# Reworking the output tail: ELU and layer-norm application moved to the Scalar engine, attention normalisation to the Vector engine

A Trainium2 kernel in raw Bass, reviewed for correctness before it was run.

## The reference

~~~python
import numpy as np
import jax
import jax.numpy as jnp
def _softmax(x, axis=-1):
    return jax.nn.softmax(x, axis=axis)
def _gelu(x):
    return jax.nn.gelu(x, approximate=True)
def _silu(x):
    return jax.nn.silu(x)
def _sigmoid(x):
    return jax.nn.sigmoid(x)
def _layernorm(x, axis=-1, eps=1e-05):
    m = jnp.mean(x, axis=axis, keepdims=True)
    v = jnp.var(x, axis=axis, keepdims=True)
    return (x - m) / jnp.sqrt(v + eps)
def _scatter_add(tgt, idx, src, axis=0):
    return tgt.at[idx].add(src)
def _segment_sum(src, seg, n):
    return jax.ops.segment_sum(src, seg, n)
kernel_name = 'mk_adj_resnorm_d1_adj_r2_b3974e'
def setup_inputs(seed: int=0):
    np.random.seed(seed)
    _w = jnp.asarray
    def _rec_inputs():
        import jax
        import jax.numpy as jnp
        _gk = jax.random.key(seed)
        x = -0.0002928 + 1 * jax.random.normal(jax.random.fold_in(_gk, 1), (2048, 512), jnp.float32)
        _w = (1.0 + jnp.arange(2048, dtype=jnp.float32)) ** (-0.5)
        _w = _w / _w.mean()
        _pij = jnp.clip(0.00195312 * _w[:, None] * _w[None, :], 0.0, 1.0)
        _a = jax.random.uniform(jax.random.fold_in(_gk, 2), (2048, 2048)) < _pij
        _af = _a.astype(jnp.float32)
        adj = _af
        return (x, adj)
    x, adj = _rec_inputs()
    def _L0_gnn_setup():
        import jax, jax.numpy as jnp
        import numpy as np
        N = 2048
        D_IN = 512
        H = 16
        DH = D_IN // H
        ALPHA = 0.2
        MASK_VAL = -65500.0
        key = jax.random.key(seed)
        ks = jax.random.split(key, 7)
        x = jax.random.normal(ks[0], (N, D_IN), dtype=jnp.float32)
        adj = jax.random.randint(ks[1], (N, N), 0, 2).astype(jnp.float32)
        s = 1.0 / np.sqrt(D_IN)
        W_seq = jax.random.normal(ks[2], (D_IN, D_IN), dtype=jnp.float32) * s
        a1 = jax.random.normal(ks[3], (DH,), dtype=jnp.float32) / np.sqrt(DH)
        a2 = jax.random.normal(ks[4], (DH,), dtype=jnp.float32) / np.sqrt(DH)
        W_out = jax.random.normal(ks[5], (D_IN, D_IN), dtype=jnp.float32) * s
        b_out = jax.random.normal(ks[6], (D_IN,), dtype=jnp.float32) * 0.01
        return {'x': x, 'adj': adj, 'W_seq': W_seq, 'a1': a1, 'a2': a2, 'W_out': W_out, 'b_out': b_out}
    _L0_gnn_all = _L0_gnn_setup()
    _L0_gnn_in = {k: v for k, v in _L0_gnn_all.items() if k in ('W_seq', 'a1', 'a2', 'W_out', 'b_out')}
    del _L0_gnn_all
    return {'x': x, 'adj': adj, 'L0_gnn_W_seq': _L0_gnn_in['W_seq'], 'L0_gnn_a1': _L0_gnn_in['a1'], 'L0_gnn_a2': _L0_gnn_in['a2'], 'L0_gnn_W_out': _L0_gnn_in['W_out'], 'L0_gnn_b_out': _L0_gnn_in['b_out']}
def reference(x, adj, L0_gnn_W_seq, L0_gnn_a1, L0_gnn_a2, L0_gnn_W_out, L0_gnn_b_out):
    import jax
    import jax.numpy as jnp
    def _L0_gnn_ref(x, adj, W_seq, a1, a2, W_out, b_out):
        import jax, jax.numpy as jnp
        import numpy as np
        N = 2048
        D_IN = 512
        H = 16
        DH = D_IN // H
        ALPHA = 0.2
        MASK_VAL = -65500.0
        seq = (x @ W_seq).reshape(N, H, DH)
        score1 = jnp.einsum('nhd,d->hn', seq, a1)
        score2 = jnp.einsum('nhd,d->hn', seq, a2)
        scores = score1[:, :, None] + score2[:, None, :]
        scores = jax.nn.leaky_relu(scores, negative_slope=ALPHA)
        scores = scores + (1.0 - adj)[None, :, :] * MASK_VAL
        attn = jax.nn.softmax(scores, axis=-1)
        hidden = jnp.einsum('hij,jhd->ihd', attn, seq).reshape(N, D_IN)
        hidden = hidden @ W_out + b_out
        return jax.nn.elu(hidden)
    x = _layernorm(x + _L0_gnn_ref(x, adj, L0_gnn_W_seq, L0_gnn_a1, L0_gnn_a2, L0_gnn_W_out, L0_gnn_b_out), axis=-1)
    return x
_drawn_inputs = setup_inputs
def setup_inputs(seed=0):
    import zlib
    import numpy as np
    out = dict(_drawn_inputs(seed))
    spreads = {}
    factors = {'L0_gnn_b_out': 7.183}
    for name, (base, spread) in spreads.items():
        noise = np.random.default_rng([zlib.crc32(name.encode()), seed]).standard_normal(out[name].shape)
        drawn = base * np.exp(spread * noise) if base else spread * noise
        out[name] = jnp.asarray(drawn.astype(out[name].dtype))
    for name, factor in factors.items():
        out[name] = (out[name] * factor).astype(out[name].dtype)
    return out
~~~

## The kernel before

This version passed the check below.

~~~python
from contextlib import ExitStack
import concourse.bass as bass
from concourse import mybir
F32 = mybir.dt.float32
F16 = mybir.dt.float16
U32 = mybir.dt.uint32
I8 = mybir.dt.int8
F8 = mybir.dt.float8e4
ALU = mybir.AluOpType
ACT = mybir.ActivationFunctionType
AX = mybir.AxisListType
P = 128
N, D, H, DH = 2048, 512, 16, 32
NT = N // P
KT = D // P
SLOPE = 0.2
EPS = 1e-5
HW = DH + 1
VW = 2 * HW
LO = (2.0 ** 11, 1.0)
TOP = 2.0 ** 13
TINY = 2.0 ** -100
EDGE = 56.0
BASE = 64.0
RING = NT
GRP = 4
GROUPS = H // GRP
ITB = 3
BANKS = -(-NT // ITB)
FULL = NT // ITB * ITB
XS, STAGE = 6, 4
FIVE, SIX, SEVEN = (1, 4, 7, 10, 13), (1, 4, 6, 9, 11, 14), (1, 3, 6, 8, 10, 12, 14)
DVE_TILES = (SIX, SIX, SEVEN, SEVEN, SIX, SIX, SIX, FIVE, SIX, SIX, SIX, FIVE, SIX, SEVEN, SEVEN, SEVEN)
TURNS = ((), (), (0,), (1,), (2,), (3,), (4, 5), (6, 7)) + tuple((t,) for t in range(8, NT))
MID, MID_AT = (0,) + (2,) * (H - 1), 7
ROUNDS = (4, 4, 4, 4, 4, 4, 4, 4, 4, 4, 4, 4, 5, 5, 6, 0)
SPLITS = ((1, 2, 3), (4,), (5,), (6,), (7,), (8,), (9,), (10,), (11,), (12,), (13,), (14,), (15,), (), (), ())
SUMS_AT = (None, 1) + (4,) * (H - 2)
VALUES_AT = ((0, 5, 10),) + ((1,),) * (H - 1)
HIGH_AT = ((3, 8, 13),) + ((6,),) * (H - 1)
LOW_AT = ((5, 10, 14),) + ((9,),) * (H - 1)
ADJ_SUMS_AT = 6
FINISH_AT = (11, 12, 13)
LAST = 6
def round_range(h):
    first = sum(ROUNDS[:h])
    return range(first, first + ROUNDS[h])
def dve_count(h, jt):
    return sum(len(DVE_TILES[k]) for k in range(h)) + sum(j in DVE_TILES[h] for j in range(jt + 1))
def act_count(h, jt):
    return NT * h + jt + 1 - dve_count(h, jt)
def gat_kernel(nc, x, adj, W_seq, a1, a2, W_out, b_out, out):
    with ExitStack() as ctx:
        def sb(name, shape, dt):
            return ctx.enter_context(nc.sbuf_tensor(name, shape, dt))
        def sem(name):
            return ctx.enter_context(nc.semaphore(name))
        adj8 = sb("adj8", [P, NT, N], I8)
        Vp = sb("Vp", [P, H, NT, 2, VW], F16)
        acc = sb("acc", [P, NT, H * HW], F32)
        abc = sb("abc", [P, 2, N], F32)
        tring = sb("tring", [P, RING, N], I8)
        low = sb("low", [P, NT, VW], F32)
        cab = sb("cab", [P, GRP, NT, VW], F32)
        ab = sb("ab", [P, NT, 2 * H], F32)
        Es = sb("Es", [P, NT, 2, H], F32)
        xp = sb("xp", [P, NT, 2, HW], F32)
        vsc = sb("vsc", [P, H], F32)
        seq = acc[:].rearrange("p t (h c) -> p t h c", c=HW)
        rows = abc[:].rearrange("p r n -> p (r n)")
        xs = rows[:, 0:XS * D].rearrange("p (r n) -> p r n", r=XS)
        xT = rows[:, XS * D:(XS + 2) * D].rearrange("p (r n) -> p r n", r=2)
        aT = abc[0:H, 1, :]
        half = D // 2
        WC = half + H
        flat = Vp[:].rearrange("p h t s c -> p (h t s c)")
        HV = NT * 2 * VW
        stage = flat[:, 0:2 * STAGE * N].bitcast(F32).rearrange("p (r n) -> p r n", r=STAGE)
        Wx = flat[:, 12 * HV:].bitcast(F32)[:, 0:2 * KT * WC].rearrange("p (k s c) -> p k s c", k=KT, s=2)
        early = flat[:, 14 * HV + 256:15 * HV].bitcast(F32)
        nbs = early[:, 0:NT * H].rearrange("p (t h) -> p t h", t=NT)
        misc = early[:, NT * H:]
        ones, mx, diag, mcol = misc[:, 0:P], misc[:, 128:160], misc[:, 160:192], misc[:, 192:193]
        Mb, vinv = misc[:, 196:196 + 2 * H], misc[:, 228:228 + H]
        idf = misc[:, 372:372 + P]
        E = tring[:, NT - 1, :].bitcast(F32).rearrange("p (t s h) -> p t s h", t=NT, s=2)
        mxc = misc[:, 244:244 + 8 * H].rearrange("p (c k) -> p c k", c=4)
        idh = flat[:, 15 * HV:15 * HV + P]
        deg = flat[:, 15 * HV + P:15 * HV + P + 4].bitcast(F32)
        noedge = flat[:, 15 * HV + P + 4:15 * HV + P + 8].bitcast(I8)
        a12 = adj8[:, 0, 0:8 * DH].bitcast(F32)
        wtmp = [acc[:, (2 + r) * KT:(3 + r) * KT, 0:D].rearrange("p k (h d) -> p k h d", h=H) for r in range(2)]
        Wo_sb = abc[:, 0, :].rearrange("p (k n) -> p k n", k=KT)
        free = flat.bitcast(F32)
        def pair(k):
            return free[:, 2 * k * D:2 * (k + 1) * D].rearrange("p (r n) -> p r n", r=2)
        xr, hT, zt, et, yt, ot = (pair(k) for k in range(6))
        HID = 4
        hid = free[:, 18 * D:(18 + HID) * D].rearrange("p (r n) -> p r n", r=HID)
        bout = free[:, 14 * D:15 * D]
        rden = free[:, 15 * D:15 * D + NT * H].rearrange("p (t h) -> p t h", t=NT)
        stats = free[:, 16 * D:16 * D + 12].rearrange("p (r c) -> p r c", r=2)
        mv = free[:, 16 * D + 12:16 * D + 16].rearrange("p (r c) -> p r c", r=2)
        rstd = free[:, 16 * D + 16:16 * D + 18]
        idl = free[:, 17 * D:17 * D + P]
        mhalf = free[:, 16 * D + 18:16 * D + 19]
        sums = ctx.enter_context(nc.psum_tensor("sums", [P, BANKS, 512], F32))
        bank = [sums[:, k, :] for k in range(BANKS)]
        bank += [ctx.enter_context(nc.psum_tensor(f"bank{k}", [P, 512], F32))[:] for k in range(BANKS, 8)]
        turned_a = (bank[0], bank[1], bank[2], bank[4])
        scratch = nc.dram_tensor("a_rows", [H, N], F32, kind="Internal")
        w_loaded, a12_loaded = [sem(f"w_loaded{k}") for k in range(KT)], sem("a12_loaded")
        x_loaded = [sem(f"x_loaded{r}") for r in range(XS)]
        adj_loaded = [sem(f"adj_loaded{r}") for r in range(STAGE)]
        ident0, ident, ident_l = sem("ident0"), sem("ident"), sem("ident_l")
        wa_prod, wa_ready = [sem("wa_prod1"), sem("wa_prod2")], sem("wa_ready")
        x_turned, x_copied, seq_made, ab_copied, seq_copied = (
            sem(s) for s in ("x_turned", "x_copied", "seq_made", "ab_copied", "seq_copied"))
        adj_cast, noedge_set, adj_fixed, adj_turned = (sem(s) for s in ("adj_cast", "noedge_set", "adj_fixed", "adj_turned"))
        adj_ready = [sem("adj_ready0"), sem("adj_ready1")]
        a_turned, a_copied, row0_spread, row0_copied = (sem(s) for s in ("a_turned", "a_copied", "row0_spread", "row0_copied"))
        a_stored = [sem(f"a_stored{c}") for c in range(4)]
        ones_set, mx_part, mx_ready, mx_turned, mcol_ready, diag_ready, mx_spread, Mb_ready = (
            sem(s) for s in ("ones_set", "mx_part", "mx_ready", "mx_turned", "mcol_ready", "diag_ready", "mx_spread", "Mb_ready"))
        e_in, e_out, r_sum, r_in, r_out = (sem(s) for s in ("e_in", "e_out", "r_sum", "r_in", "r_out"))
        vsc_step, scales_set, e_scaled = sem("vsc_step"), sem("scales_set"), sem("e_scaled")
        xp_made, high_made, v_ready = sem("xp_made"), sem("high_made"), sem("v_ready")
        abc_loaded = [sem("abc_loaded0"), sem("abc_loaded1")]
        above, u_ready, t_ready, t_free = sem("above"), sem("u_ready"), sem("t_ready"), sem("t_free")
        bank0_done, low_copied, joined = sem("bank0_done"), sem("low_copied"), sem("joined")
        adj_done, adj_copied, fin_step = sem("adj_done"), sem("adj_copied"), sem("fin_step")
        wo_loaded, bout_loaded = sem("wo_loaded"), sem("bout_loaded")
        xr_loaded = [sem("xr_loaded0"), sem("xr_loaded1")]
        stored = [sem("stored0"), sem("stored1")]
        den_inv, rden_ready, mhalf_set = sem("den_inv"), sem("rden_ready"), sem("mhalf_set")
        hid_ready, h_turned, h_copied, z_made = (sem(s) for s in ("hid_ready", "h_turned", "h_copied", "z_made"))
        z_ready, zmin_ready, e_ready, elu_ready, y_ready = (sem(s) for s in ("z_ready", "zmin_ready", "e_ready", "elu_ready", "y_ready"))
        stats_ready, mv_ready, v_eps, rstd_ready, out_ready = (sem(s) for s in ("stats_ready", "mv_ready", "v_eps", "rstd_ready", "out_ready"))
        block = ctx.enter_context(nc.Block())
        x_n = x.rearrange("(q p s) d -> q s p d", p=P, s=2)
        out_n = out.rearrange("(q p s) d -> q s p d", p=P, s=2)
        adj_n = adj.rearrange("(q p s) n -> q s p n", p=P, s=2)
        def x_t(t):
            return x_n[t // 2, t % 2]
        def slot(jt):
            return tring[:, jt, :]
        def slot_free(eng, h, jt):
            if h > 0:
                eng.wait_ge(t_free, NT * (h - 1) + jt + 1)
            else:
                eng.wait_ge(adj_turned, NT)
        def row(h):
            return abc[:, h % 2, :]
        def row_loaded(eng, h):
            if h == 0:
                eng.wait_ge(row0_copied, 4)
            else:
                eng.wait_ge(abc_loaded[h % 2], 16 * ((h + 1) // 2))
        @block.sync
        def _(sp):
            def load_x(t):
                if t >= XS:
                    sp.wait_ge(x_turned, t - XS + 1)
                sp.dma_start(xs[:, t % XS, :], x_t(t)).then_inc(x_loaded[t % XS], 16)
            def load_adj(t):
                if t >= STAGE:
                    sp.wait_ge(adj_cast, t - STAGE + 1)
                sp.dma_start(stage[:, t % STAGE, :], adj_n[t // 2, t % 2]).then_inc(adj_loaded[t % STAGE], 16)
            load_x(0)
            for k in range(KT):
                sp.dma_start(Wx[:, k, :, 0:half], W_seq[k * P:(k + 1) * P, :].rearrange("p (s c) -> p s c", s=2)).then_inc(w_loaded[k], 16)
            for t in range(1, XS - 2):
                load_x(t)
            for t in range(NT):
                load_adj(t)
                if t + XS - 2 < NT:
                    load_x(t + XS - 2)
            for c in range(4):
                sp.wait_ge(a_copied, c + 1)
                sp.dma_start(scratch[:, c * 512:(c + 1) * 512], aT[:, c * 512:(c + 1) * 512]).then_inc(a_stored[c], 16)
            for c in range(4):
                sp.wait_ge(a_stored[c], 16)
            sp.wait_ge(row0_spread, 4)
            for h in range(1, H):
                if h == 1:
                    sp.wait_ge(seq_made, NT)
                if h >= 2:
                    sp.wait_ge(t_ready, NT * (h - 1))
                sp.dma_start(row(h), scratch[h:h + 1, :].partition_broadcast(P)).then_inc(abc_loaded[h % 2], 16)
            sp.wait_ge(t_ready, NT * (H - 1))
            sp.dma_start(Wo_sb, W_out.rearrange("(k p) n -> p k n", p=P)).then_inc(wo_loaded, 16)
            sp.wait_ge(t_free, NT * (H - 2))
            sp.dma_start(bout, b_out.rearrange("(o d) -> o d", o=1).partition_broadcast(P)).then_inc(bout_loaded, 16)
            for i in range(NT + 2):
                r = i % 2
                if i < NT:
                    if i >= 2:
                        sp.wait_ge(y_ready, i - 1)
                    sp.dma_start(xr[:, r, :], x_t(i)).then_inc(xr_loaded[r], 16)
                if i >= 2:
                    sp.wait_ge(out_ready, i - 1)
                    sp.dma_start(out_n[(i - 2) // 2, i % 2], ot[:, r, :]).then_inc(stored[r], 16)
            for q in range(2):
                sp.wait_ge(stored[q], 16 * NT // 2)
        @block.tensor
        def _(pe):
            pe.wait_ge(ident, 2)
            def turn_x(t):
                r = t % 2
                pe.wait_ge(x_loaded[t % XS], 16 * (t // XS + 1))
                if t >= 2:
                    pe.wait_ge(x_copied, t - 1)
                for k in range(KT):
                    mm = pe.transpose(bank[r][:, k * P:(k + 1) * P], xs[:, t % XS, k * P:(k + 1) * P], idf)
                mm.then_inc(x_turned, 1)
            def project(t, columns=slice(0, WC)):
                r = t % 2
                if columns.start == 0:
                    pe.wait_ge(x_copied, t + 1)
                    if t >= 2:
                        pe.wait_ge(seq_copied, t - 1)
                for k in range(KT):
                    if t == 0 and columns.start == 0:
                        pe.wait_ge(w_loaded[k], 16)
                    if t == 0 and columns.start > 0:
                        pe.wait_ge(wa_ready, 2 * k + 2)
                    for s in range(2):
                        mm = pe.matmul(bank[2 + 2 * s + r][:, columns], xT[:, r, k * P:(k + 1) * P], Wx[:, k, s, columns],
                                       start=(k == 0 and columns.start == 0), stop=(k == KT - 1), skip_group_check=(t < 2))
                if columns.stop == WC:
                    mm.then_inc(seq_made, 1)
            def turn_adj(it):
                r = it % 2
                pe.wait_ge(adj_fixed, it + 1)
                if it >= 2:
                    pe.wait_ge(adj_ready[r], it // 2)
                for q in range(NT // 2):
                    mm = pe.transpose(bank[6 + r].bitcast(F16)[:, q * P:(q + 1) * P],
                                      tring[:, it, 2 * q * P:2 * (q + 1) * P].bitcast(F16), idh)
                mm.then_inc(adj_turned, 1)
            def turn_a(tiles):
                for t in tiles:
                    mm = pe.transpose(turned_a[t // 4][0:H, t % 4 * P:(t % 4 + 1) * P], ab[:, t, 0:H], idf)
                    if t % 4 == 3:
                        mm.then_inc(a_turned, 1)
            turn_x(0)
            project(0, slice(0, half))
            turn_x(1)
            project(1, slice(0, half))
            turn_x(2)
            for t in range(2):
                project(t, slice(half, WC))
            for t in range(2, NT - 1):
                turn_x(t + 1)
                project(t)
                for it in TURNS[t]:
                    turn_adj(it)
            pe.wait_ge(x_copied, NT)
            pe.wait_ge(ab_copied, NT // 2)
            turn_a(range(0, NT // 2))
            project(NT - 1)
            pe.wait_ge(seq_copied, NT - 1)
            turn_a(range(NT // 2, NT - 1))
            turn_adj(NT - 1)
            pe.wait_ge(ab_copied, NT)
            turn_a(range(NT - 1, NT))
            def spread_row0(c):
                pe.wait_ge(a_copied, c + 1)
                pe.matmul(turned_a[c], ones[0:1, :], aT[0:1, c * 512:(c + 1) * 512], start=True, stop=True).then_inc(row0_spread, 1)
            pe.wait_ge(ones_set, 1)
            spread_row0(0)
            pe.wait_ge(mx_ready, 1)
            pe.wait_ge(adj_ready[0], NT // 2)
            pe.transpose(bank[6][0:2 * H, 0:P], mx, idf).then_inc(mx_turned, 1)
            spread_row0(1)
            pe.wait_ge(diag_ready, 1)
            pe.matmul(bank[6][:, 0:2 * H], ones[0:2 * H, :], diag[0:2 * H, :], start=True, stop=True).then_inc(mx_spread, 1)
            spread_row0(2)
            spread_row0(3)
            pe.wait_ge(row0_copied, 4)
            pe.wait_ge(seq_copied, NT)
            pe.wait_ge(Mb_ready, 1)
            for s in range(2):
                pe.wait_ge(adj_ready[s], NT // 2)
            def mask_products(h, jt, tiles):
                for it in tiles:
                    b, c = it // ITB, it % ITB
                    mm = pe.matmul(bank[b][:, c * 2 * VW:(c + 1) * 2 * VW],
                                   slot(jt)[:, it * P:(it + 1) * P].bitcast(F8), Vp[:, h, jt, :, :],
                                   start=(jt == 0 and c == 0), stop=(jt == NT - 1), skip_group_check=True)
                return mm
            def adj_products(s):
                it, g = s % NT, s // NT
                pe.wait_ge(v_ready, GRP * (g + 1) + 1)
                if s >= 2:
                    pe.wait_ge(adj_copied, s - 1)
                for jt in range(NT):
                    for part in range(2):
                        mm = pe.matmul(bank[6 + s % 2][:, 0:GRP * HW], adj8[:, jt, it * P:(it + 1) * P].bitcast(F8),
                                       Vp[:, GRP * g:GRP * (g + 1), jt, part, HW:VW],
                                       start=(jt == 0 and part == 0), stop=(jt == NT - 1 and part == 1))
                mm.then_inc(adj_done, 1)
            for h in range(H):
                pe.wait_ge(v_ready, h + 2 if h > 0 else 1)
                if h > 0:
                    pe.wait_ge(joined, h)
                for jt in range(NT if h < H - 1 else NT - LAST):
                    if h == 0 and jt == NT // 2:
                        pe.wait_ge(v_ready, 2)
                    pe.wait_ge(t_ready, NT * h + jt + 1)
                    mask_products(h, jt, range(NT)).then_inc(t_free, 1)
                    if jt == MID_AT:
                        for s in round_range(h)[:MID[h]]:
                            adj_products(s)
                if h == H - 1:
                    for b in range(BANKS):
                        for jt in range(NT - LAST, NT):
                            if b == 0:
                                pe.wait_ge(t_ready, NT * h + jt + 1)
                            mm = mask_products(h, jt, range(b * ITB, min((b + 1) * ITB, NT)))
                        if b == 0:
                            mm.then_inc(bank0_done, 1)
                    mm.then_inc(t_free, LAST)
                for s in round_range(h)[MID[h]:]:
                    adj_products(s)
            pe.wait_ge(wo_loaded, 16)
            pe.wait_ge(ident_l, 2)
            pe.wait_ge(adj_copied, NT * GROUPS)
            for i in range(NT + 1):
                if i < NT:
                    pe.wait_ge(hid_ready, i + 1)
                    if i >= 2:
                        pe.wait_ge(h_copied, i - 1)
                    for k in range(KT):
                        mm = pe.transpose(bank[6 + i % 2][:, k * P:(k + 1) * P], hid[:, i % HID, k * P:(k + 1) * P], idl)
                    mm.then_inc(h_turned, 1)
                if i >= 1:
                    q = (i - 1) % 2
                    pe.wait_ge(h_copied, i)
                    if i <= 2:
                        pe.wait_ge(joined, H + i - 1)
                    else:
                        pe.wait_ge(z_ready, i - 2)
                    for k in range(KT):
                        mm = pe.matmul(bank[q], hT[:, q, k * P:(k + 1) * P], Wo_sb[:, k, :],
                                       start=(k == 0), stop=(k == KT - 1))
                    mm.then_inc(z_made, 1)
        @block.scalar
        def _(act):
            act.dma_start(a12[:, 0:DH], a1.rearrange("(o d) -> o d", o=1).partition_broadcast(P)).then_inc(a12_loaded, 16)
            act.dma_start(a12[:, DH:2 * DH], a2.rearrange("(o d) -> o d", o=1).partition_broadcast(P)).then_inc(a12_loaded, 16)
            def copy_x(t):
                r = t % 2
                act.wait_ge(x_turned, t + 1)
                if t >= 2:
                    act.wait_ge(seq_made, t - 1)
                act.copy(xT[:, r, :], bank[r]).then_inc(x_copied, 1)
            def cast_adj(it):
                r = it % 2
                act.wait_ge(adj_loaded[it % STAGE], 16 * (it // STAGE + 1))
                if it >= 2:
                    act.wait_ge(noedge_set, it - 1)
                act.activation(tring[:, it, :], stage[:, it % STAGE, :], ACT.Copy, bias=BASE, scale=EDGE,
                               accum_out=deg[:, r:r + 1]).then_inc(adj_cast, 1)
            def copy_adj(it):
                act.wait_ge(adj_turned, it + 1)
                turned = bank[7].bitcast(I8).rearrange("p (q i s) -> p q s i", q=NT // 2, s=2)
                act.activation(adj8[:].rearrange("p (q s) n -> p q s n", s=2)[:, :, :, it * P:(it + 1) * P],
                               turned, ACT.Copy, bias=-BASE).then_inc(adj_ready[1], 1)
            copy_x(0)
            for t in range(NT):
                if t + 1 < NT:
                    copy_x(t + 1)
                cast_adj(t)
                if t > 0:
                    for it in TURNS[t - 1]:
                        if it % 2 == 1:
                            copy_adj(it)
            def copy_a(c):
                act.wait_ge(a_turned, c + 1)
                act.copy(aT[:, c * 512:(c + 1) * 512], turned_a[c][0:H, :]).then_inc(a_copied, 1)
            for c in range(4):
                copy_a(c)
            def copy_row0(c):
                act.wait_ge(row0_spread, c + 1)
                act.copy(row(0)[:, c * 512:(c + 1) * 512], turned_a[c]).then_inc(row0_copied, 1)
            copy_adj(NT - 1)
            copy_row0(0)
            copy_row0(1)
            act.wait_ge(e_in, 1)
            act.activation(E[:, :, 1, :], E[:, :, 0, :], ACT.Exp, scale=-SLOPE).then_inc(e_out, 1)
            act.wait_ge(e_out, 1)
            act.activation(E[:, :, 0, :], E[:, :, 0, :], ACT.Exp, scale=-1.0).then_inc(e_out, 1)
            copy_row0(2)
            copy_row0(3)
            def split_high(k, tiles=slice(0, NT)):
                act.wait_ge(xp_made, k + 2 if k > 0 else tiles.stop // (NT // 2))
                for s in range(2):
                    high = act.activation(Vp[:, k, tiles, 0, s * HW:(s + 1) * HW], xp[:, tiles, s, :], ACT.Copy, scale=1.0 / LO[s])
                high.then_inc(high_made, 1)
            def copy_adj_sums(s):
                it, g = s % NT, s // NT
                act.wait_ge(adj_done, s + 1)
                act.activation(acc[:, it, GRP * HW * g:GRP * HW * (g + 1)], bank[6 + s % 2][:, 0:GRP * HW],
                               ACT.Copy).then_inc(adj_copied, 1)
            def by_bank(tiles):
                return sums[:, tiles.start // ITB:tiles.stop // ITB, 0:ITB * 2 * VW].rearrange("p b (c w) -> p b c w", c=ITB)
            def copy_low(tiles):
                for s in range(2):
                    if tiles.stop <= FULL:
                        into = low[:, tiles, s * HW:(s + 1) * HW].rearrange("p (b c) w -> p b c w", c=ITB)
                        made = by_bank(tiles)[:, :, :, VW + s * HW:VW + (s + 1) * HW]
                    else:
                        into, made = low[:, FULL, s * HW:(s + 1) * HW], bank[BANKS - 1][:, VW + s * HW:VW + (s + 1) * HW]
                    copied = act.activation(into, made, ACT.Copy, scale=1.0 / LO[s])
                return copied
            for h in range(H):
                row_loaded(act, h)
                among, behind = ([], []) if h == 0 else (list(round_range(h - 1)[:MID[h - 1]]), list(round_range(h - 1)[MID[h - 1]:]))
                for jt in range(NT):
                    if jt not in DVE_TILES[h]:
                        slot_free(act, h, jt)
                        if h == 0 and jt == NT - 1:
                            act.wait_ge(e_scaled, 2)
                        act.activation(slot(jt), row(h), ACT.Sign, bias=ab[:, jt, H + h:H + h + 1],
                                       scale=-1.0).then_inc(u_ready, 1)
                    if h == 0 and jt == 0:
                        split_high(0, slice(0, NT // 2))
                        split_high(0, slice(NT // 2, NT))
                    if h == 0 and jt == 3:
                        act.wait_ge(r_in, 1)
                        act.activation(ab[:, :, 0:H], ab[:, :, 0:H], ACT.Exp, scale=SLOPE - 1.0).then_inc(r_out, 1)
                    if jt < ADJ_SUMS_AT and among:
                        copy_adj_sums(among.pop(0))
                    if h > 0 and jt == SUMS_AT[h]:
                        act.wait_ge(joined, h - 1)
                        act.wait_ge(t_free, NT * h)
                        copy_low(slice(0, FULL))
                        copy_low(slice(FULL, NT)).then_inc(low_copied, 1)
                    if jt >= ADJ_SUMS_AT and behind:
                        copy_adj_sums(behind.pop(0))
                    for k, at in zip(SPLITS[h], HIGH_AT[h]):
                        if jt == at:
                            split_high(k)
            act.wait_ge(joined, H - 1)
            act.wait_ge(bank0_done, 1)
            copy_low(slice(0, ITB)).then_inc(low_copied, 1)
            act.wait_ge(t_free, NT * H)
            copy_low(slice(ITB, FULL))
            copy_low(slice(FULL, NT)).then_inc(low_copied, 1)
            for i in range(NT + 1):
                if i < NT:
                    act.wait_ge(h_turned, i + 1)
                    if i >= 2:
                        act.wait_ge(z_made, i - 1)
                    act.copy(hT[:, i % 2, :], bank[6 + i % 2]).then_inc(h_copied, 1)
                if i >= 1:
                    act.wait_ge(zmin_ready, i)
                    act.activation(et[:, (i - 1) % 2, :], et[:, (i - 1) % 2, :], ACT.Exp).then_inc(e_ready, 1)
        @block.vector
        def _(dve):
            dve.wait_ge(a12_loaded, 32)
            for k in range(KT):
                dve.wait_ge(w_loaded[k], 16)
                dve.tensor_tensor(wtmp[0][:, k].rearrange("p (s h) d -> p s h d", s=2),
                                  Wx[:, k, :, 0:half].rearrange("p s (h d) -> p s h d", d=DH),
                                  a12[:, 0:DH].unsqueeze(1).unsqueeze(1).to_broadcast([P, 2, H // 2, DH]), ALU.mult).then_inc(wa_prod[0], 1)
                for r in range(2):
                    dve.wait_ge(wa_prod[r], k + 1)
                    dve.tensor_reduce(Wx[:, k, r, half:WC], wtmp[r][:, k], AX.X, ALU.add).then_inc(wa_ready, 1)
            dve.memset(ones, 1.0).then_inc(ones_set, 1)
            def fix_adj(it):
                r, rows = it % 2, tring[:, it, :].bitcast(U32)
                dve.wait_ge(adj_cast, it + 1)
                dve.tensor_scalar(noedge[:, 4 * r:4 * r + 4], deg[:, r:r + 1].to_broadcast([P, 4]), N * BASE, EDGE,
                                  ALU.is_equal, ALU.mult).then_inc(noedge_set, 1)
                dve.wait_ge(noedge_set, it + 1)
                dve.tensor_tensor(rows, rows, noedge[:, 4 * r:4 * r + 4].bitcast(U32).to_broadcast([P, N // 4]),
                                  ALU.bitwise_or).then_inc(adj_fixed, 1)
            def copy_ab(t):
                r = t % 2
                dve.wait_ge(seq_made, t + 1)
                dve.tensor_copy(ab[:, t, 0:H], bank[2 + r][:, half:WC])
                dve.tensor_scalar(ab[:, t, H:2 * H], bank[4 + r][:, half:WC], -1.0, None, ALU.mult).then_inc(ab_copied, 1)
                for s in range(2):
                    dve.tensor_reduce(nbs[:, t, s * H // 2:(s + 1) * H // 2],
                                      bank[2 + 2 * s + r][:, 0:half].rearrange("p (h d) -> p h d", d=DH), AX.X, ALU.max,
                                      apply_absolute_value=True).then_inc(mx_part, 1)
            def copy_seq(t):
                for s in range(2):
                    copied = dve.tensor_copy(seq[:, t, s * H // 2:(s + 1) * H // 2, 0:DH],
                                             bank[2 + 2 * s + t % 2][:, 0:half].rearrange("p (h d) -> p h d", d=DH))
                copied.then_inc(seq_copied, 1)
            def largest(c):
                dve.wait_ge(ab_copied, 4 * c + 4)
                dve.wait_ge(mx_part, 8 * c + 8 + 2 * c)
                dve.tensor_reduce(mxc[:, c, 0:H], ab[:, 4 * c:4 * c + 4, H:2 * H].rearrange("p t h -> p h t"), AX.X, ALU.min,
                                  negate=True).then_inc(mx_part, 1)
                dve.tensor_reduce(mxc[:, c, H:2 * H], nbs[:, 4 * c:4 * c + 4].rearrange("p t h -> p h t"), AX.X,
                                  ALU.max).then_inc(mx_part, 1)
            def copy_adj(it):
                dve.wait_ge(adj_turned, it + 1)
                turned = bank[6].bitcast(I8).rearrange("p (q i s) -> p q s i", q=NT // 2, s=2)
                dve.tensor_scalar(adj8[:].rearrange("p (q s) n -> p q s n", s=2)[:, :, :, it * P:(it + 1) * P],
                                  turned, -BASE, None, ALU.add).then_inc(adj_ready[0], 1)
            for t in range(NT):
                fix_adj(t)
                if t > 0:
                    for it in TURNS[t - 1]:
                        if it % 2 == 0:
                            copy_adj(it)
                copy_ab(t)
                if t < NT - 1:
                    copy_seq(t)
                if t % 4 == 3:
                    largest(t // 4)
            dve.wait_ge(mx_part, 10 * (NT // 4))
            dve.tensor_reduce(mx, mxc.rearrange("p c k -> p k c"), AX.X, ALU.max).then_inc(mx_ready, 1)
            copy_seq(NT - 1)
            dve.wait_ge(mx_turned, 1)
            dve.tensor_reduce(mcol[0:2 * H, :], bank[6][0:2 * H, 0:P], AX.X, ALU.max).then_inc(mcol_ready, 1)
            dve.wait_ge(mcol_ready, 1)
            dve.tensor_scalar(diag[0:2 * H, :], idf[0:2 * H, 0:2 * H], mcol[0:2 * H, :], None, ALU.mult).then_inc(diag_ready, 1)
            dve.wait_ge(mx_spread, 1)
            dve.tensor_copy(Mb, bank[6][:, 0:2 * H]).then_inc(Mb_ready, 1)
            dve.wait_ge(Mb_ready, 1)
            Mrow = Mb[:, 0:H].unsqueeze(1).to_broadcast([P, NT, H])
            dve.tensor_tensor(E[:, :, 0, :], ab[:, :, H:2 * H], Mrow, ALU.add).then_inc(e_in, 1)
            dve.tensor_scalar(vsc[:], Mb[:, H:2 * H], TINY, None, ALU.max).then_inc(vsc_step, 1)
            dve.wait_ge(vsc_step, 1)
            dve.tensor_scalar(vsc[:].bitcast(U32), vsc[:].bitcast(U32), 0x7F800000, None, ALU.bitwise_and).then_inc(vsc_step, 1)
            dve.wait_ge(vsc_step, 2)
            dve.reciprocal(vinv, vsc[:]).then_inc(vsc_step, 1)
            dve.wait_ge(vsc_step, 3)
            dve.tensor_scalar(vinv, vinv, TOP, None, ALU.mult).then_inc(vsc_step, 1)
            dve.wait_ge(vsc_step, 4)
            dve.wait_ge(e_out, 2)
            for s in range(2):
                dve.scalar_tensor_tensor(out=Es[:, :, s, :], in0=E[:, :, s, :], scalar=LO[s],
                                         in1=vinv.unsqueeze(1).to_broadcast([P, NT, H]), op0=ALU.mult,
                                         op1=ALU.mult).then_inc(e_scaled, 1)
            dve.wait_ge(e_scaled, 2)
            dve.wait_ge(scales_set, 1)
            dve.wait_ge(seq_copied, NT)
            def values(k, tiles=slice(0, NT)):
                n = tiles.stop - tiles.start
                dve.tensor_tensor(xp[:, tiles], seq[:, tiles, k, :].unsqueeze(2).to_broadcast([P, n, 2, HW]),
                                  Es[:, tiles, :, k:k + 1].to_broadcast([P, n, 2, HW]), ALU.mult).then_inc(xp_made, 1)
            def split_low(k, tiles=slice(0, NT)):
                dve.wait_ge(high_made, k + 2 if k > 0 else tiles.stop // (NT // 2))
                for s in range(2):
                    low = dve.scalar_tensor_tensor(out=Vp[:, k, tiles, 1, s * HW:(s + 1) * HW],
                                                   in0=Vp[:, k, tiles, 0, s * HW:(s + 1) * HW], scalar=-LO[s],
                                                   in1=xp[:, tiles, s, :], op0=ALU.mult, op1=ALU.add)
                low.then_inc(v_ready, 1)
            def join(h, tiles):
                into, lo = cab[:, h % GRP, tiles, :], low[:, tiles, :]
                if tiles.stop <= FULL:
                    high = sums[:, tiles.start // ITB:tiles.stop // ITB, 0:ITB * 2 * VW].rearrange("p b (c w) -> p b c w", c=ITB)[:, :, :, 0:VW]
                    into, lo = (t.rearrange("p (b c) w -> p b c w", c=ITB) for t in (into, lo))
                else:
                    high, into, lo = bank[BANKS - 1][:, 0:VW], cab[:, h % GRP, FULL, :], low[:, FULL, :]
                return dve.tensor_tensor(into, lo, high, ALU.add)
            def finish(step, first, n, done, tiles=slice(0, NT)):
                nt, k = tiles.stop - tiles.start, first % GRP
                part = [cab[:, k:k + n, tiles, s * HW:(s + 1) * HW].rearrange("p h t c -> p t h c") for s in range(2)]
                acc_h, R = seq[:, tiles, first:first + n, :], ab[:, tiles, first:first + n]
                if step == 0:
                    dve.wait_ge(adj_copied, NT * (first // GRP + 1))
                    dve.tensor_tensor(acc_h, acc_h, part[1], ALU.subtract).then_inc(fin_step, 1)
                if step == 1:
                    dve.wait_ge(r_out, 1)
                    dve.wait_ge(fin_step, 3 * done + 1)
                    dve.tensor_tensor(acc_h, acc_h, R.unsqueeze(3).to_broadcast([P, nt, n, HW]), ALU.mult).then_inc(fin_step, 1)
                if step == 2:
                    dve.wait_ge(fin_step, 3 * done + 2)
                    dve.tensor_tensor(acc_h, acc_h, part[0], ALU.add).then_inc(fin_step, 1)
            for q in range(2):
                values(0, slice(q * NT // 2, (q + 1) * NT // 2))
            for h in range(H):
                row_loaded(dve, h)
                def compare(jt):
                    slot_free(dve, h, jt)
                    dve.tensor_scalar(slot(jt), row(h), ab[:, jt, H + h:H + h + 1], -1.0,
                                      ALU.is_gt, ALU.mult).then_inc(above, 1)
                for jt in range(NT):
                    if jt + 1 in DVE_TILES[h]:
                        compare(jt + 1)
                    if h == 0 and jt == 0:
                        for s in range(2):
                            dve.wait_ge(adj_ready[s], NT // 2)
                    if jt in DVE_TILES[h]:
                        dve.wait_ge(above, dve_count(h, jt))
                    else:
                        dve.wait_ge(u_ready, act_count(h, jt))
                    words = slot(jt).bitcast(U32)
                    dve.tensor_tensor(words, adj8[:, jt, :].bitcast(U32), words, ALU.bitwise_and).then_inc(t_ready, 1)
                    if h == 0 and jt == 0:
                        split_low(0, slice(0, NT // 2))
                        split_low(0, slice(NT // 2, NT))
                        dve.wait_ge(a_turned, 4)
                        dve.tensor_tensor(ab[:, :, 0:H], ab[:, :, 0:H], Mrow, ALU.add).then_inc(r_sum, 1)
                        dve.wait_ge(r_sum, 1)
                        dve.tensor_scalar(ab[:, :, 0:H], ab[:, :, 0:H], 0.0, None, ALU.max).then_inc(r_in, 1)
                    if h > 0 and jt == SUMS_AT[h]:
                        dve.wait_ge(low_copied, h)
                        if h > GRP:
                            dve.wait_ge(fin_step, 3 * (h - GRP))
                        join(h - 1, slice(0, FULL))
                        join(h - 1, slice(FULL, NT)).then_inc(joined, 1)
                    for k, at in zip(SPLITS[h], LOW_AT[h]):
                        if jt == at:
                            split_low(k)
                    for k, at in zip(SPLITS[h], VALUES_AT[h]):
                        if jt == at:
                            dve.wait_ge(v_ready, k + 1)
                            values(k)
                    if h >= GRP and jt in FINISH_AT:
                        finish(FINISH_AT.index(jt), h - GRP, 1, h - GRP)
            for part, tiles in enumerate((slice(0, ITB), slice(ITB, NT))):
                done = H - GRP + 2 * part
                dve.wait_ge(joined, H - 1)
                for step in range(3):
                    finish(step, H - GRP, GRP - 1, done, tiles)
                dve.wait_ge(low_copied, H + part)
                if part == 0:
                    join(H - 1, tiles).then_inc(joined, 1)
                else:
                    join(H - 1, slice(ITB, FULL))
                    join(H - 1, slice(FULL, NT)).then_inc(joined, 1)
                dve.wait_ge(joined, H + part)
                for step in range(3):
                    finish(step, H - 1, 1, done + 1, tiles)
                dve.wait_ge(fin_step, 3 * (done + 2))
                dve.reciprocal(rden[:, tiles], seq[:, tiles, :, DH]).then_inc(den_inv, 1)
                dve.wait_ge(den_inv, 1 + part)
                dve.tensor_tensor(rden[:, tiles], rden[:, tiles], vsc[:].unsqueeze(1).to_broadcast([P, tiles.stop - tiles.start, H]),
                                  ALU.mult).then_inc(rden_ready, 1)
            dve.wait_ge(bout_loaded, 16)
            for i in range(NT + 2):
                r, q = i % 2, (i - 1) % 2
                if i < NT:
                    dve.wait_ge(z_made, i + 1)
                    dve.tensor_tensor(zt[:, r, :], bank[r], bout, ALU.add).then_inc(z_ready, 1)
                if 1 <= i <= NT:
                    dve.wait_ge(e_ready, i)
                    if i >= 3:
                        dve.wait_ge(out_ready, i - 2)
                    dve.scalar_tensor_tensor(out=yt[:, q, :], in0=zt[:, q, :], scalar=0.0, in1=et[:, q, :],
                                             op0=ALU.max, op1=ALU.add).then_inc(elu_ready, 1)
                if i < NT:
                    dve.wait_ge(z_ready, i + 1)
                    dve.tensor_scalar(et[:, r, :], zt[:, r, :], 0.0, None, ALU.min).then_inc(zmin_ready, 1)
                if 1 <= i <= NT:
                    dve.wait_ge(elu_ready, i)
                    dve.wait_ge(xr_loaded[q], 16 * ((i - 1) // 2 + 1))
                    dve.scalar_tensor_tensor(out=yt[:, q, :], in0=yt[:, q, :], scalar=-1.0, in1=xr[:, q, :],
                                             op0=ALU.add, op1=ALU.add).then_inc(y_ready, 1)
                if 1 <= i <= NT:
                    dve.wait_ge(y_ready, i)
                    dve.bn_stats(stats[:, q, :], yt[:, q, :]).then_inc(stats_ready, 1)
                    dve.wait_ge(stats_ready, i)
                    dve.bn_aggr(mv[:, q, :], stats[:, q, :]).then_inc(mv_ready, 1)
                if i >= 2:
                    dve.wait_ge(rstd_ready, i - 1)
                    if i >= 4:
                        dve.wait_ge(stored[r], 16 * (i // 2 - 1))
                    dve.tensor_scalar(ot[:, r, :], yt[:, r, :], mv[:, r, 0:1], rstd[:, r:r + 1],
                                      ALU.subtract, ALU.mult).then_inc(out_ready, 1)
        @block.gpsimd
        def _(pool):
            pool.memset(idf, 0.0).then_inc(ident0, 1)
            pool.memset(idh, 0.0).then_inc(ident0, 1)
            pool.wait_ge(ident0, 2)
            for t in (idf, idh):
                pool.affine_select(out=t, in_=t, compare_op=ALU.not_equal, fill=1.0, base=0,
                                   pattern=[[-1, P]], channel_multiplier=1).then_inc(ident, 1)
            pool.wait_ge(a12_loaded, 32)
            for k in range(KT):
                pool.wait_ge(w_loaded[k], 16)
                pool.tensor_tensor(wtmp[1][:, k].rearrange("p (s h) d -> p s h d", s=2),
                                   Wx[:, k, :, 0:half].rearrange("p s (h d) -> p s h d", d=DH),
                                   a12[:, DH:2 * DH].unsqueeze(1).unsqueeze(1).to_broadcast([P, 2, H // 2, DH]), ALU.mult).then_inc(wa_prod[1], 1)
            pool.wait_ge(vsc_step, 2)
            pool.wait_ge(seq_copied, NT)
            pool.tensor_copy(seq[:, :, :, DH], vsc[:].unsqueeze(1).to_broadcast([P, NT, H])).then_inc(scales_set, 1)
            pool.wait_ge(t_free, NT * (H - 2))
            pool.memset(idl, 0.0).then_inc(ident_l, 1)
            pool.wait_ge(ident_l, 1)
            pool.affine_select(out=idl, in_=idl, compare_op=ALU.not_equal, fill=1.0, base=0,
                               pattern=[[-1, P]], channel_multiplier=1).then_inc(ident_l, 1)
            pool.wait_ge(rden_ready, 1)
            pool.memset(mhalf, -0.5).then_inc(mhalf_set, 1)
            def hidden(i):
                if i >= HID:
                    pool.wait_ge(h_turned, i - HID + 1)
                pool.tensor_tensor(hid[:, i % HID, :].rearrange("p (h d) -> p h d", h=H), seq[:, i, :, 0:DH],
                                   rden[:, i, :].unsqueeze(2).to_broadcast([P, H, DH]), ALU.mult).then_inc(hid_ready, 1)
            def inverse_deviation(i):
                r = i % 2
                pool.wait_ge(mv_ready, i + 1)
                if i >= 2:
                    pool.wait_ge(out_ready, i - 1)
                pool.tensor_scalar(rstd[:, r:r + 1], mv[:, r, 1:2], EPS, None, ALU.add).then_inc(v_eps, 1)
                pool.wait_ge(v_eps, i + 1)
                pool.tensor_tensor(rstd[:, r:r + 1], rstd[:, r:r + 1], mhalf, ALU.pow).then_inc(rstd_ready, 1)
            for i in range(HID):
                if i == ITB:
                    pool.wait_ge(rden_ready, 2)
                hidden(i)
            pool.wait_ge(mhalf_set, 1)
            for i in range(NT):
                if i + HID < NT:
                    hidden(i + HID)
                inverse_deviation(i)
_INS = ["x", "adj", "L0_gnn_W_seq", "L0_gnn_a1", "L0_gnn_a2", "L0_gnn_W_out", "L0_gnn_b_out"]
def kernel(**inputs):
    import numpy as _np
    import concourse.bacc as _bacc
    from concourse import mybir as _mybir
    from concourse.bass_utils import run_bass_kernel_spmd as _run
    nc = _bacc.Bacc("TRN2", target_bir_lowering=False, num_devices=1)
    arrays, args = {}, []
    for name in _INS:
        a = _np.ascontiguousarray(inputs[name])
        arrays[f"in_{name}_dram"] = a
        args.append(nc.dram_tensor(f"in_{name}_dram", a.shape, _mybir.dt.from_np(a.dtype), kind="ExternalInput").ap())
    args.append(nc.dram_tensor("out_0_dram", (N, D), F32, kind="ExternalOutput").ap())
    gat_kernel(nc, *args)
    r = _run(nc, [arrays], core_ids=[0])
    return r.results[0]["out_0_dram"]
~~~

## The change

The tail that turns attention sums into the projected, ELU-activated and layer-normalised output is rebalanced across engines. The Scalar engine forms exp(min(z, 0)) itself as a Relu followed by an Exp, and it applies the layer norm as one Identity activation with a per-partition scale and a shift of -mean·rstd prepared by GpSimd. The Vector engine takes over the softmax division from GpSimd, three tiles ahead of use. It also writes the final tile's output itself, under a semaphore of its own, so that every semaphore keeps a single producer.

~~~diff
--- before.py
+++ after.py
@@ -101,8 +101,9 @@
         rden = free[:, 15 * D:15 * D + NT * H].rearrange("p (t h) -> p t h", t=NT)
         stats = free[:, 16 * D:16 * D + 12].rearrange("p (r c) -> p r c", r=2)
         mv = free[:, 16 * D + 12:16 * D + 16].rearrange("p (r c) -> p r c", r=2)
         rstd = free[:, 16 * D + 16:16 * D + 18]
+        shift = free[:, 16 * D + 20:16 * D + 22]
         idl = free[:, 17 * D:17 * D + P]
         mhalf = free[:, 16 * D + 18:16 * D + 19]
         sums = ctx.enter_context(nc.psum_tensor("sums", [P, BANKS, 512], F32))
         bank = [sums[:, k, :] for k in range(BANKS)]
@@ -133,9 +134,10 @@
         xr_loaded = [sem("xr_loaded0"), sem("xr_loaded1")]
         stored = [sem("stored0"), sem("stored1")]
         den_inv, rden_ready, mhalf_set = sem("den_inv"), sem("rden_ready"), sem("mhalf_set")
         hid_ready, h_turned, h_copied, z_made = (sem(s) for s in ("hid_ready", "h_turned", "h_copied", "z_made"))
-        z_ready, zmin_ready, e_ready, elu_ready, y_ready = (sem(s) for s in ("z_ready", "zmin_ready", "e_ready", "elu_ready", "y_ready"))
+        shift_ready, out_last = sem("shift_ready"), sem("out_last")
+        z_ready, zneg_ready, e_ready, elu_ready, y_ready = (sem(s) for s in ("z_ready", "zneg_ready", "e_ready", "elu_ready", "y_ready"))
         stats_ready, mv_ready, v_eps, rstd_ready, out_ready = (sem(s) for s in ("stats_ready", "mv_ready", "v_eps", "rstd_ready", "out_ready"))
         block = ctx.enter_context(nc.Block())
         x_n = x.rearrange("(q p s) d -> q s p d", p=P, s=2)
         out_n = out.rearrange("(q p s) d -> q s p d", p=P, s=2)
@@ -197,9 +199,12 @@
                     if i >= 2:
                         sp.wait_ge(y_ready, i - 1)
                     sp.dma_start(xr[:, r, :], x_t(i)).then_inc(xr_loaded[r], 16)
                 if i >= 2:
-                    sp.wait_ge(out_ready, i - 1)
+                    if i <= NT:
+                        sp.wait_ge(out_ready, i - 1)
+                    else:
+                        sp.wait_ge(out_last, 1)
                     sp.dma_start(out_n[(i - 2) // 2, i % 2], ot[:, r, :]).then_inc(stored[r], 16)
             for q in range(2):
                 sp.wait_ge(stored[q], 16 * NT // 2)
         @block.tensor
@@ -447,17 +452,31 @@
             copy_low(slice(0, ITB)).then_inc(low_copied, 1)
             act.wait_ge(t_free, NT * H)
             copy_low(slice(ITB, FULL))
             copy_low(slice(FULL, NT)).then_inc(low_copied, 1)
-            for i in range(NT + 1):
-                if i < NT:
-                    act.wait_ge(h_turned, i + 1)
-                    if i >= 2:
-                        act.wait_ge(z_made, i - 1)
-                    act.copy(hT[:, i % 2, :], bank[6 + i % 2]).then_inc(h_copied, 1)
+            def turn_hidden(i):
+                act.wait_ge(h_turned, i + 1)
+                if i >= 2:
+                    act.wait_ge(z_made, i - 1)
+                act.copy(hT[:, i % 2, :], bank[6 + i % 2]).then_inc(h_copied, 1)
+            turn_hidden(0)
+            turn_hidden(1)
+            for i in range(NT):
+                r, q = i % 2, (i - 1) % 2
+                act.wait_ge(z_ready, i + 1)
+                if i >= 2:
+                    act.wait_ge(elu_ready, i - 1)
+                act.activation(et[:, r, :], zt[:, r, :], ACT.Relu, scale=-1.0).then_inc(zneg_ready, 1)
+                act.wait_ge(zneg_ready, i + 1)
+                act.activation(et[:, r, :], et[:, r, :], ACT.Exp, scale=-1.0).then_inc(e_ready, 1)
+                if i + 2 < NT:
+                    turn_hidden(i + 2)
                 if i >= 1:
-                    act.wait_ge(zmin_ready, i)
-                    act.activation(et[:, (i - 1) % 2, :], et[:, (i - 1) % 2, :], ACT.Exp).then_inc(e_ready, 1)
+                    act.wait_ge(shift_ready, i)
+                    if i >= 3:
+                        act.wait_ge(stored[q], 16 * ((i - 1) // 2))
+                    act.activation(ot[:, q, :], yt[:, q, :], ACT.Identity, bias=shift[:, q:q + 1],
+                                   scale=rstd[:, q:q + 1]).then_inc(out_ready, 1)
         @block.vector
         def _(dve):
             dve.wait_ge(a12_loaded, 32)
             for k in range(KT):
@@ -616,8 +635,13 @@
                             dve.wait_ge(v_ready, k + 1)
                             values(k)
                     if h >= GRP and jt in FINISH_AT:
                         finish(FINISH_AT.index(jt), h - GRP, 1, h - GRP)
+            def hidden(i):
+                if i >= HID:
+                    dve.wait_ge(h_turned, i - HID + 1)
+                dve.tensor_tensor(hid[:, i % HID, :].rearrange("p (h d) -> p h d", h=H), seq[:, i, :, 0:DH],
+                                  rden[:, i, :].unsqueeze(2).to_broadcast([P, H, DH]), ALU.mult).then_inc(hid_ready, 1)
             for part, tiles in enumerate((slice(0, ITB), slice(ITB, NT))):
                 done = H - GRP + 2 * part
                 dve.wait_ge(joined, H - 1)
                 for step in range(3):
@@ -635,39 +659,44 @@
                 dve.reciprocal(rden[:, tiles], seq[:, tiles, :, DH]).then_inc(den_inv, 1)
                 dve.wait_ge(den_inv, 1 + part)
                 dve.tensor_tensor(rden[:, tiles], rden[:, tiles], vsc[:].unsqueeze(1).to_broadcast([P, tiles.stop - tiles.start, H]),
                                   ALU.mult).then_inc(rden_ready, 1)
+                dve.wait_ge(rden_ready, 1 + part)
+                if part == 0:
+                    for i in range(ITB):
+                        hidden(i)
             dve.wait_ge(bout_loaded, 16)
-            for i in range(NT + 2):
-                r, q = i % 2, (i - 1) % 2
-                if i < NT:
-                    dve.wait_ge(z_made, i + 1)
-                    dve.tensor_tensor(zt[:, r, :], bank[r], bout, ALU.add).then_inc(z_ready, 1)
-                if 1 <= i <= NT:
-                    dve.wait_ge(e_ready, i)
-                    if i >= 3:
-                        dve.wait_ge(out_ready, i - 2)
-                    dve.scalar_tensor_tensor(out=yt[:, q, :], in0=zt[:, q, :], scalar=0.0, in1=et[:, q, :],
-                                             op0=ALU.max, op1=ALU.add).then_inc(elu_ready, 1)
-                if i < NT:
-                    dve.wait_ge(z_ready, i + 1)
-                    dve.tensor_scalar(et[:, r, :], zt[:, r, :], 0.0, None, ALU.min).then_inc(zmin_ready, 1)
-                if 1 <= i <= NT:
-                    dve.wait_ge(elu_ready, i)
-                    dve.wait_ge(xr_loaded[q], 16 * ((i - 1) // 2 + 1))
-                    dve.scalar_tensor_tensor(out=yt[:, q, :], in0=yt[:, q, :], scalar=-1.0, in1=xr[:, q, :],
-                                             op0=ALU.add, op1=ALU.add).then_inc(y_ready, 1)
-                if 1 <= i <= NT:
-                    dve.wait_ge(y_ready, i)
-                    dve.bn_stats(stats[:, q, :], yt[:, q, :]).then_inc(stats_ready, 1)
-                    dve.wait_ge(stats_ready, i)
-                    dve.bn_aggr(mv[:, q, :], stats[:, q, :]).then_inc(mv_ready, 1)
+            def statistics(i):
+                r = i % 2
+                dve.wait_ge(y_ready, i + 1)
+                dve.bn_stats(stats[:, r, :], yt[:, r, :]).then_inc(stats_ready, 1)
+                dve.wait_ge(stats_ready, i + 1)
                 if i >= 2:
-                    dve.wait_ge(rstd_ready, i - 1)
-                    if i >= 4:
-                        dve.wait_ge(stored[r], 16 * (i // 2 - 1))
-                    dve.tensor_scalar(ot[:, r, :], yt[:, r, :], mv[:, r, 0:1], rstd[:, r:r + 1],
-                                      ALU.subtract, ALU.mult).then_inc(out_ready, 1)
+                    dve.wait_ge(shift_ready, i - 1)
+                dve.bn_aggr(mv[:, r, :], stats[:, r, :]).then_inc(mv_ready, 1)
+            for i in range(NT):
+                r = i % 2
+                dve.wait_ge(z_made, i + 1)
+                dve.tensor_tensor(zt[:, r, :], bank[r], bout, ALU.add).then_inc(z_ready, 1)
+                if i > 0:
+                    statistics(i - 1)
+                if i + ITB < NT:
+                    hidden(i + ITB)
+                dve.wait_ge(e_ready, i + 1)
+                if i >= 2:
+                    dve.wait_ge(out_ready, i - 1)
+                dve.scalar_tensor_tensor(out=yt[:, r, :], in0=zt[:, r, :], scalar=0.0, in1=et[:, r, :],
+                                         op0=ALU.max, op1=ALU.add).then_inc(elu_ready, 1)
+                dve.wait_ge(elu_ready, i + 1)
+                dve.wait_ge(xr_loaded[r], 16 * (i // 2 + 1))
+                dve.scalar_tensor_tensor(out=yt[:, r, :], in0=yt[:, r, :], scalar=-1.0, in1=xr[:, r, :],
+                                         op0=ALU.add, op1=ALU.add).then_inc(y_ready, 1)
+            statistics(NT - 1)
+            r = (NT - 1) % 2
+            dve.wait_ge(rstd_ready, NT)
+            dve.wait_ge(stored[r], 16 * ((NT - 1) // 2))
+            dve.tensor_scalar(ot[:, r, :], yt[:, r, :], mv[:, r, 0:1], rstd[:, r:r + 1],
+                              ALU.subtract, ALU.mult).then_inc(out_last, 1)
         @block.gpsimd
         def _(pool):
             pool.memset(idf, 0.0).then_inc(ident0, 1)
             pool.memset(idh, 0.0).then_inc(ident0, 1)
@@ -688,31 +717,22 @@
             pool.memset(idl, 0.0).then_inc(ident_l, 1)
             pool.wait_ge(ident_l, 1)
             pool.affine_select(out=idl, in_=idl, compare_op=ALU.not_equal, fill=1.0, base=0,
                                pattern=[[-1, P]], channel_multiplier=1).then_inc(ident_l, 1)
-            pool.wait_ge(rden_ready, 1)
             pool.memset(mhalf, -0.5).then_inc(mhalf_set, 1)
-            def hidden(i):
-                if i >= HID:
-                    pool.wait_ge(h_turned, i - HID + 1)
-                pool.tensor_tensor(hid[:, i % HID, :].rearrange("p (h d) -> p h d", h=H), seq[:, i, :, 0:DH],
-                                   rden[:, i, :].unsqueeze(2).to_broadcast([P, H, DH]), ALU.mult).then_inc(hid_ready, 1)
             def inverse_deviation(i):
                 r = i % 2
                 pool.wait_ge(mv_ready, i + 1)
                 if i >= 2:
                     pool.wait_ge(out_ready, i - 1)
                 pool.tensor_scalar(rstd[:, r:r + 1], mv[:, r, 1:2], EPS, None, ALU.add).then_inc(v_eps, 1)
                 pool.wait_ge(v_eps, i + 1)
                 pool.tensor_tensor(rstd[:, r:r + 1], rstd[:, r:r + 1], mhalf, ALU.pow).then_inc(rstd_ready, 1)
-            for i in range(HID):
-                if i == ITB:
-                    pool.wait_ge(rden_ready, 2)
-                hidden(i)
+                if i < NT - 1:
+                    pool.wait_ge(rstd_ready, i + 1)
+                    pool.tensor_scalar(shift[:, r:r + 1], mv[:, r, 0:1], rstd[:, r:r + 1], -1.0, ALU.mult, ALU.mult).then_inc(shift_ready, 1)
             pool.wait_ge(mhalf_set, 1)
             for i in range(NT):
-                if i + HID < NT:
-                    hidden(i + HID)
                 inverse_deviation(i)
 _INS = ["x", "adj", "L0_gnn_W_seq", "L0_gnn_a1", "L0_gnn_a2", "L0_gnn_W_out", "L0_gnn_b_out"]
 def kernel(**inputs):
     import numpy as _np
~~~

## The check

The check is the build for the chip, then a run in the instruction-level simulator with its race detector on. The run must end, and the outputs must be finite and agree with the reference within bounds. The ways it can end:

A. it passes
B. a data race: two accesses to the same memory (SBUF, PSUM or DRAM) that nothing orders, a PSUM bank conflict among them
C. a semaphore race: a wait that different increments can meet, or an increment or clear that is not ordered with a wait and can change what the wait sees
D. deadlock or hang: instructions wait on each other for ever, whether the build finds the cycle, the simulator stops, or the run times out
E. NaN or inf turns up in an output or on the way
F. wrong values: finite, but they differ from the reference by more than the check allows
G. a read of memory that was never written or still holds another tile's data, or an access out of bounds
H. the build refuses the kernel: no space, an operand or instruction that the hardware rules do not allow, or a check of the builder such as low-precision accumulation
I. the chip stops the program with an error

## The review, before the run

Only the tail changes, so the review covers its buffers, its counts and the order in which each engine waits.

**Least trusted place: the two-slot ring through `yt`, `mv`, `rstd`, `shift`, `ot`, now shared by DVE, Pool, ACT and SP.**
- `yt`: ACT reads tile i-1 after `act.wait_ge(shift_ready, i)`. That wait chains back through Pool, `mv_ready`, and DVE's own waits on `stats_ready` and `y_ready`. DVE rewrites the slot at step i after `dve.wait_ge(out_ready, i - 1)`, which means tile i-2 is out. Safe.
- `mv`: Pool's last read of tile i-2 is the shift. `bn_aggr` of tile i waits `shift_ready, i - 1`. Safe.
- `rstd`, `shift`: Pool rewrites a slot after `out_ready, i - 1`, when ACT has consumed tile i-2. ACT's scale read is covered because Pool waits `rstd_ready, i + 1` before it makes the shift. Safe.
- `stats`: before `bn_stats` of tile i, DVE has waited `out_ready, i - 1`, which implies that aggregation of tile i-2 finished.
- `ot`: tile j = i-1 waits `stored[q]` at 16·(j//2), so every earlier store of that parity has landed. Tile 15 waits 16·7 on `stored[1]`, covering tiles 1 to 13. One store per slot semaphore is in flight at a time.

**ELU.**
- `et`: Relu for tile i waits `elu_ready, i - 1`, so DVE has finished reading tile i-2. Exp waits `zneg_ready`.
- `zt`: DVE's rewrite at step i follows its earlier wait on `e_ready`, which covers tile i-2's Relu.
- exp(-relu(-z)) equals exp(min(z,0)), and the argument never goes positive.

**Counts.**
- `out_ready`: 15 increments, all from ACT at steps 1 to 15. SP asks for at most 15 (i = 16), then `out_last` 1. Pool's largest wait is 14, and DVE's is also 14.
- `shift_ready`: 15, with the largest wait 15 at ACT step 15. `statistics(15)` asks for 14.
- `rstd_ready`: 16, matching the final DVE wait.
- `hid_ready`: 3 from part 0, then 13 in the loop, giving 16.
- `rden_ready`: 2, waited as `1 + part` before any `hidden` call.
- `fin_step` reaches 42 and 48, as waited.

**Deadlock.**
- PE transposing tile 3 needs `hidden(3)`, issued by DVE in step 0 after `z_made` 1. That product needs only tiles 0 and 1 of `hid` and `joined` 16.
- ACT step i calls `turn_hidden(i + 2)`, whose `hid` tile came from DVE step i-1. PE's transpose of it needs only `h_copied, i + 1`.
- DVE step i waits `e_ready, i + 1`. ACT must first finish step i-1, which needs the shift of tile i-2, whose statistics DVE issued in step i-1.
- Before ACT writes tile i-1 it needs the store of tile i-3, which SP issues at its step i-1. No cycle found.

**`hid` and early `mhalf`.**
- `hid` occupies fp32 columns 9216 to 11263, inside heads 8 to 10 of `Vp`. DVE writes it after `low_copied` 16, which follows `bank0_done` and hence all PE reads of those heads. Reuse waits `h_turned, i - HID + 1`.
- The `mhalf` memset lost its `rden_ready` wait. It lies at column 8210, in head 7, and `t_free` at NT·14 already precedes it. That is past head 7's mask products and group 1's adjacency products.
- `shift` is at 8212 and 8213, clear of `mhalf` (8210) and `idl` (8704).

**PSUM.** Banks 0 and 1 keep `joined` and `z_ready`. Banks 6 and 7 keep `h_copied`. The ACT and DVE reads are unchanged in kind.

**Build and numerics.** Identity takes a [P,1] scale and bias. The Trainium skill's "ScalarE: Activation LUTs" says ACTIVATE accepts both as per-partition pointers, and that relu and identity sit in every table set. All operands start at partition 0. The two new semaphores leave the total near 96. y·rstd - mean·rstd loses little in fp32 here, since the mean is not large against the deviation.

Residual doubt lies in Pool's pointer-scalar `tensor_scalar` and in an ordering edge the detector might demand.

Chances: A 0.88, B 0.04, C 0.015, D 0.02, E 0.005, F 0.015, G 0.005, H 0.015, I 0.005.

Forecast: A

## The result

The version passed the check. It also gave the right result on a Trainium2 chip.

## Which parts matter

Each of these was run through the same check:

- the change without its part at lines 692 to 714 (from `pool.wait_ge(rden_ready, 1)`) of the kernel before: failed with a data race ("RaceCondition: Single-core race (core 0) / WRITE(Vp) without proper synchronization with prior op WRITE(Vp) which is DVE instruction #652, but this WRITE is only synchronized with DVE instructions through #651. / Prior Instruction I-9596 : DVE TensorTensor wait:S[rden_ready]>=1 out=[dt.float32@Vp_set+9216:[[16896, 128], [1, 512]]] in=[dt.float32@acc_set:[[8448, 128], [33, 16], [1, 32]], dt.float32@Vp_set+7680:[[16896, 128], [1, 16], [0, 32]]] op=AluOpType.mult  update:S[hid_ready]++1")

## Why

**The handover of `hid` is the one place that a run decides.** The division of the attention sums moves from Pool to DVE, so DVE must become the only writer of the four-slot ring `hid`.

With the Pool hunk left out, Pool keeps its own `hidden` beside DVE's, and the check stops with a data race. The prior write in the message starts at `Vp_set+9216`. That is 18·512, slot 0 of `hid`. It reads `rden` at 7680 = 15·512, which is tile 0, so it is DVE's `hidden(0)`.

Pool's `hidden(0)` would write the same slot with `pool.wait_ge(rden_ready, 1)` as its latest wait on DVE. A wait on the instruction before DVE's write does not cover that write, and the message says so: "only synchronized with DVE instructions through #651". The printed text does not name the later writer; the code leaves Pool's `hidden` as the one that fits. The full change deletes every such call, so DVE order and `dve.wait_ge(h_turned, i - HID + 1)` govern reuse.

**How far `hidden` runs ahead.** PE's iteration i+1 waits `hid_ready, i + 2` before it makes the product that raises `z_made` to i+1. DVE's step i waits `z_made, i + 1` before its own `hidden` call. Tile i+1 must therefore be issued in an earlier DVE step. With `hidden(i + ITB)` and ITB = 3 it is issued two steps earlier, or before the loop for the first tiles. With a lead of one tile, DVE would hold the tile behind a wait on PE, and PE would wait for that tile: a deadlock (not run).

**`yt`, `et`, `mv`, `rstd`.** These slots are covered twice. DVE's rewrite of `yt` at step i waits `out_ready, i - 1`. It also waits `e_ready, i + 1`, and the Exp behind that stands after the Identity of tile i-2 in ACT's code. By the same kind of chain, Pool's wait on `mv_ready` is met only after DVE has waited for tile i-2's output. Dropping one of these waits might change nothing; this is not run.

**ACT's write of `ot` has only one guard.** Nothing but `act.wait_ge(stored[q], 16 * ((i - 1) // 2))` holds ACT back from a store still reading the slot. At i = 3 it asks for 16, the store of tile 0. One store fewer would be a wait for 0, and tile 2 could overwrite tile 0 in flight (not run).

**`shift` and `rstd` reach ACT through one wait.** Pool waits `rstd_ready, i + 1` before it makes the shift, so `shift_ready` vouches for both operands of the Identity.

**The last tile.** DVE writes tile 15 and raises `out_last`, and ACT alone raises `out_ready`, 15 times. Before that write DVE has waited for `stored[1]` at 112, which implies `out_ready` at 14. Tile 14's Identity may still be running. Had DVE raised `out_ready`, SP's wait for 15 could be met by DVE's increment in place of ACT's (not run).

**Same-engine reads.** DVE now reads `rden` itself, after `dve.wait_ge(rden_ready, 1 + part)`. The Trainium skill's "VectorE: DVE Perf Modes" warns that consecutive Vector instructions are not safe for read-after-write without a semaphore. The new ACT pair Relu and Exp has its own `zneg_ready` wait.

**Numbers.** exp(-relu(-z)) is exp(min(z, 0)), and y·rstd plus (-mean·rstd) is (y - mean)·rstd. The passing result confirms both within the bounds.

**What is not settled.** The left-out hunk also holds the Pool instruction that makes `shift`. That run stopped at the `hid` race, so it says nothing about `shift`. Each wait named above other than the `hid` handover rests on reading, together with the pass of the whole version.

## On a chip

The Trainium skill's "ScalarE: Activation LUTs" measures the chip's table-driven exp off by up to 165 ULP for inputs in [1,2), while the tail's arguments here are at most 0. For this version the reported chip run gave the right result, for these inputs only.

## The review in hindsight

The forecast was right. The steps that decided it are the ring walk over `yt`, `mv`, `rstd`, `shift` and `ot`, and the counts, above all "`out_ready`: 15 increments, all from ACT at steps 1 to 15", which shows the single producer. The deadlock walk placed `hidden(3)` and, from i = 1 on, the `hid` tile behind `turn_hidden(i + 2)` in the right DVE steps.

One real gap remains. The run shows that the Pool hunk is load-bearing, and the code points to the removal of Pool's `hidden`. The review counts "`hid_ready`: 3 from part 0, then 13 in the loop, giving 16" and checks reuse, but never states that Pool no longer writes `hid` or raises `hid_ready`. The deleted lines in the Pool block show it.

It also named the two-slot ring as least trusted without noting that most of its waits for a free slot are implied by others, while the `stored` waits for `ot` stand alone.

## What to carry to other kernels

When work moves from one engine to another, check that the old engine's copy is gone as well as that the new one is ordered: here, leaving Pool's part in place gave two unordered writers of `hid` and a data race. A wait on the instruction before a write does not order that write; look for a semaphore raised by the completion of the write itself or of a later compute instruction of the same engine, or by something that has waited for that completion. When the engine that now produces a value also consumes it, look for a semaphore wait between the two, since program order alone can leave the read stale.
